# A change to a kernel

A Trainium2 kernel in Tile. Each change is traced through the code before it is run; then its result is given, and at the end why.

## The inputs

From the reference program:

~~~python
kernel_name = 'mk_conv_attn_hybrid_d4_conv_nchw96_8ba86c'
~~~

The reference program's inputs, by name, type and shape:

~~~text
x: float32 [4, 96, 64, 64]
L0_conv_ln_g: float32 [2, 96]
L0_conv_ln_b: float32 [2, 96]
L0_conv_in_w: float32 [2, 96, 384]
L0_conv_conv_w: float32 [2, 192, 4]
L0_conv_conv_b: float32 [2, 192]
L0_conv_xproj_w: float32 [2, 192, 38]
L0_conv_dt_w: float32 [2, 6, 192]
L0_conv_dt_b: float32 [2, 192]
L0_conv_A_log: float32 [2, 192, 16]
L0_conv_Dp: float32 [2, 192]
L0_conv_out_w: float32 [2, 192, 96]
L0_conv_gp_w: float32 [96, 96]
L0_conv_gp_b: float32 [96]
L0_conv_fus_w: float32 [96, 192]
L0_conv_fus_b: float32 [96]
L0_conv_bn_g: float32 [96]
L0_conv_bn_b: float32 [96]
L1_conv_conv_w: float32 [96, 1, 7, 7]
L1_conv_conv_b: float32 [96]
L1_conv_ln_g: float32 [96]
L1_conv_ln_b: float32 [96]
L1_conv_w1: float32 [96, 384]
L1_conv_b1: float32 [384]
L1_conv_w2: float32 [384, 96]
L1_conv_b2: float32 [96]
L1_conv_layer_scale: float32 [96, 1, 1]
L2_attn_Wqkv: float32 [96, 288]
L2_attn_bqkv: float32 [288]
L2_attn_Wff: float32 [96, 96]
L2_attn_bff: float32 [96]
L2_ffn_W1: float32 [384, 96]
L2_ffn_b1: float32 [384]
L2_ffn_W2: float32 [96, 384]
L2_ffn_b2: float32 [96]
L3_attn_w1: float32 [192, 96]
L3_attn_bn1_gamma: float32 [192]
L3_attn_bn1_beta: float32 [192]
L3_attn_bn1_mean: float32 [192]
L3_attn_bn1_var: float32 [192]
L3_attn_r: float32 [192, 192]
L3_attn_i: float32 [192, 192]
L3_attn_rb: float32 [192]
L3_attn_ib: float32 [192]
L3_attn_w2: float32 [96, 192]
L3_attn_bn2_gamma: float32 [96]
L3_attn_bn2_beta: float32 [96]
L3_attn_bn2_mean: float32 [96]
L3_attn_bn2_var: float32 [96]
L3_ffn_W1: float32 [384, 96]
L3_ffn_b1: float32 [384]
L3_ffn_W2: float32 [96, 384]
L3_ffn_b2: float32 [96]
~~~

## The kernel

This version passes the check below. Parts that the changes do not touch are left out, as marked.

~~~python
from contextlib import ExitStack
import numpy as np
import concourse.bass as bass
import concourse.tile as tile
from concourse import mybir
from concourse.masks import make_identity
F32 = mybir.dt.float32
F16 = mybir.dt.float16
F8 = mybir.dt.float8e5
BF16 = mybir.dt.bfloat16
AF = mybir.ActivationFunctionType
ALU = mybir.AluOpType
PSUM = bass.MemoryType.PSUM
DRAM = bass.MemoryType.DRAM
B, C, HW, L = 4, 96, 64, 4096
NT = B * L
T = 1024
NSC = L // T
MB = 512
EPS = 1e-5
DIN, NST, DTR = 192, 16, 6
# ... lines 22 to 41 left out
class Net:
    def __init__(self, tc, ins, out):
        self.tc, self.nc, self.ins, self.out = tc, tc.nc, ins, out
# ... lines 45 to 50 left out
    def layernorm(self, *args, **kwargs):
        for _ in self.layernorm_steps(*args, **kwargs):
            pass
    def layernorm_steps(self, x, out, pool, psum, tag="ps", fp8=False):
        nc = self.nc
        n = x.shape[-1]
        ps = psum.tile([128, n], F32, name="ln_ps", tag=tag)[:C]
        for a in range(0, n, MB):
            nc.tensor.matmul(ps[:, a : a + MB], self.ones, x[:, a : a + MB], start=True, stop=True)
        xc = pool.tile([C, n], F32, name="ln_xc", tag="w1")
        nc.vector.scalar_tensor_tensor(xc, ps, -1.0 / C, x, ALU.mult, ALU.add)
        sq = pool.tile([C, n], F32, name="ln_sq", tag="w2")
        nc.scalar.activation(sq, xc, AF.Square)
        yield
        ps = psum.tile([128, n], F32, name="ln_ps2", tag=tag)[:C]
        for a in range(0, n, MB):
            nc.tensor.matmul(ps[:, a : a + MB], self.ones, sq[:, a : a + MB], start=True, stop=True)
        rs = pool.tile([C, n], F32, name="ln_rs", tag="w3")
        nc.scalar.activation(rs, ps, AF.Ln, scale=1.0 / C, bias=self.eps[:C])
        nc.scalar.activation(rs, rs, AF.Exp, scale=-0.5)
        yield
        if fp8:
            nc.vector.tensor_mul(out, xc, rs, saturate=False)
        else:
            nc.vector.tensor_mul(out, xc, rs)
    def rsqrt(self, pool, src, name):
# ... lines 77 to 79 left out
        nc.scalar.activation(r, src, AF.Sqrt, bias=self.eps[:p])
        nc.vector.reciprocal(r, r)
        return r
    def consts(self, ctx):
        tc, nc, ins = self.tc, self.nc, self.ins
# ... lines 85 to 87 left out
        nc.sync.dma_start(self.vec, ins["vec96"])
        self.vec128 = pool.tile([128, NV128], F32, name="vec128")
        nc.sync.dma_start(self.vec128, ins["vec128"])
        self.ones = pool.tile([C, C], F32, name="ones")
        nc.vector.memset(self.ones, 1.0)
        self.eps = pool.tile([128, 1], F32, name="eps")
        nc.vector.memset(self.eps, EPS)
        self.ident = pool.tile([128, 128], F32, name="ident")
        make_identity(nc, self.ident)
        self.stats = pool.tile([C, NT // MB, 6], F32, name="stats")
        self.osc = pool.tile([C, 1], F32, name="osc")
        self.osh = pool.tile([C, 1], F32, name="osh")
    def layer0(self, dram, scratch):
        tc, nc, ins = self.tc, self.nc, self.ins
        x_in = ins["x"]
        with ExitStack() as ctx:
            cp = ctx.enter_context(tc.tile_pool(name="l0c", bufs=1))
            psum = ctx.enter_context(tc.tile_pool(name="l0p", bufs=2, space=PSUM))
            psum_x = ctx.enter_context(tc.tile_pool(name="l0x", bufs=2, space=PSUM))
            psum_y = ctx.enter_context(tc.tile_pool(name="l0y", bufs=1, space=PSUM))
            exp_ln = lambda: tc.keep_in_program_order(nc.scalar.preload_act_table_set(ACT_EXP_LN))
            exp_ln()
            def load(pool, name, shape, dtype=F32):
                t = pool.tile(shape, dtype, name=name)
                nc.sync.dma_start(t, ins[name])
                return t
            def small(rows, cols):
                return psum.tile([128, MB], F32, name="w_ps", tag="ps")[:rows, :cols]
            center = cp.tile([C, C], F32, name="center")
            nc.vector.tensor_scalar_add(center, self.ident[:C, :C], -1.0 / C)
# ... lines 118 to 130 stand in the diff
            nega = cp.tile([128, 48], F32, name="nega")
            fbias = cp.tile([C, B], F32, name="fbias")
            pooled = cp.tile([C, B * NSC], F32, name="pooled")
            with tc.tile_pool(name="l0s", bufs=1) as wk:
                nc.scalar.activation(nega, self.v128("A", 0, 48), AF.Exp)
                nc.vector.tensor_scalar_mul(nega, nega, -1.0)
                in_w = load(wk, "in_w", [C, 2, HID])
                rows = wk.tile([C + 1, 2 * 4 * DIN], F32, name="conv_rows")
                nc.sync.dma_start(rows, ins["conv_rows"].partition_broadcast(C + 1))
                rows = rows.rearrange("p (i k d) -> p i k d", i=2, k=4)
                bias = wk.tile([C + 1, 2, DIN], F32, name="conv_bias")
                nc.sync.dma_start(bias[C:], ins["conv_bias"])
                aug = wk.tile([C, C + 1], F32, name="aug")
                for i in range(2):
                    nc.vector.tensor_scalar_mul(aug[:, :C], self.ident[:C, :C], self.v(f"ln_g{i}"))
                    nc.vector.tensor_copy(aug[:, C:], self.v(f"ln_b{i}"))
                    ps = small(C + 1, HID)
                    nc.tensor.matmul(ps, aug, in_w[:, i], start=True, stop=True)
                    for k in range(4):
                        nc.vector.tensor_mul(
                            w_x[:, i, :, k, :],
                            ps[:, :DIN].rearrange("p (h c) -> p h c", h=2),
                            rows[:, i, k].rearrange("p (h c) -> p h c", h=2),
                        )
                    b = bias[C:, i].rearrange("p (h c) -> p h c", h=2)
                    nc.vector.tensor_add(w_x[C:, i, :, 3, :], w_x[C:, i, :, 3, :], b)
                    nc.vector.tensor_copy(w_z[:, i], ps[:, DIN:].rearrange("p (h c) -> p h c", h=2))
# ... lines 158 to 164 stand in the diff
                    nc.tensor.matmul(ps, owt[:, h * C : (h + 1) * C], fus[:, 0, :], start=True, stop=True)
                    nc.vector.tensor_copy(fo[:, h, :], ps)
            wk = ctx.enter_context(tc.tile_pool(name="l0w", bufs=1))
            halo = cp.tile([C + 1, B, 2, 3], F32, name="halo")
# ... lines 169 to 176 stand in the diff
            def tile_ps(rows=C):
                return psum.tile([128, MB], F32, name="ps", tag="ps")[:rows]
            def mm(ps, w, rhs, start=True, stop=True, shift=0, **kw):
                for at in halves:
                    at_in = slice(at.start + shift, at.stop + shift)
                    nc.tensor.matmul(ps[:, at], w, rhs[:, at_in], start=start, stop=stop, **kw)
            def exp_set():
                nc.scalar.preload_act_table_set(ACT_EXP_LN)
            def global_pool():
                for b in range(B):
                    for s in range(NSC):
                        xt = wk.tile([128, T], F32, name="gp_x", tag="hs", bufs=9)[:C]
                        nc.sync.dma_start(xt, x_in[b, :, s * T : (s + 1) * T])
                        k = b * NSC + s
                        nc.vector.reduce_sum(pooled[:, k : k + 1], xt, axis=mybir.AxisListType.X)
                    yield
                pool4 = cp.tile([C, B], F32, name="pool4")
                nc.vector.reduce_sum(pool4, pooled.rearrange("p (b s) -> p b s", b=B), axis=mybir.AxisListType.X)
                ps = small(C, B)
                nc.tensor.matmul(ps, gpw, pool4, start=True, stop=True)
                gp = cp.tile([C, B], F32, name="gp")
                nc.scalar.activation(gp, ps, AF.Relu, scale=1.0 / L, bias=self.v("gp_b"))
                yield
                ps = small(C, B)
                nc.tensor.matmul(ps, fus[:, 1, :], gp, start=True, stop=True)
                nc.scalar.activation(fbias, ps, AF.Identity, bias=self.v("fus_b"))
                yield
            def load_x(b, s, i):
# ... lines 205 to 304 stand in the diff
                    nc.sync.dma_start(
                        t[32 * s4 : 32 * s4 + 32], made["cd"][row + s4 : row + s4 + 1].to_broadcast([32, T])
                    )
                return t
            def load_c(made, g):
# ... lines 310 to 321 stand in the diff
            NTL = len(order)
            last = len(items) * NTL
            def column(t):
                h, g, j = order[t]
                return (h * 3 + j) * 4 + g
            def rep(m):
                k, t = divmod(m, NTL)
                x = psum_x.tile([128, T], F32, name="rep", tag="xu")
                mm(x, sel_b[:, order[t][1], :], made[k]["r3"])
                u = psum_x.tile([128, T], F32, name="u", tag="xu")
                return x, u
            def exp(m):
                k, t = divmod(m, NTL)
                h, g, j = order[t]
                col = items[k][2] * 24 + column(t)
                if g == 3:
                    da = psum_x.tile([128, T], F32, name="dap", tag="xu")
                else:
                    da = wk.tile([128, T], F32, name="da", tag="da", bufs=AHEAD + 1)
                made[k]["da", t] = da
                nc.scalar.activation(da, made[k]["dd", h, j], AF.Exp, scale=nega[:, col : col + 1])
            def times_b(m):
                k, t = divmod(m, NTL)
                h, _, j = order[t]
                u = made[k]["u"] = wk.tile([128, T], F32, name="up", tag="up")
                nc.gpsimd.tensor_mul(u, made[k]["ud", h, j], made[k]["brep"])
            def scan(m, x, u):
                k, t = divmod(m, NTL)
                b, s, i = items[k]
                h, g, j = order[t]
                if g == 3:
                    u = made[k].pop("u")
                else:
                    nc.vector.tensor_mul(u, made[k]["ud", h, j], x)
                hs = made[k]["hs", t] = wk.tile([128, T], F32, name="hs", tag="hs", bufs=9)
                col = column(t)
                st = state[:, b, i, col : col + 1]
                nc.vector.tensor_tensor_scan(hs, made[k].pop(("da", t)), u, 0.0 if s == 0 else st, ALU.mult, ALU.add)
            def times_c(m):
                k, t = divmod(m, NTL)
                b, s, i = items[k]
                hs = made[k]["hs", t]
                col = column(t)
                if s < NSC - 1:
                    nc.gpsimd.tensor_copy(state[:, b, i, col : col + 1], hs[:, T - 1 :])
# ... lines 367 to 373 stand in the diff
                    nc.tensor.matmul(
                        made[k]["y"][32 * j : 32 * j + 32, at],
                        sel_r,
                        made[k]["hs", t][:, at],
                        start=False,
                        stop=True,
# ... lines 380 to 396 stand in the diff
                a = b * L + s * T
                for at in halves:
                    ps = made[k]["out", at.start]
                    if i == 0:
                        nc.scalar.copy(o[:, at], ps)
                    else:
                        nc.scalar.activation(o[:, at], ps, AF.Identity, bias=fbias[:, b : b + 1])
                        nc.vector.bn_stats(self.stats[:, (a + at.start) // MB, :], o[:, at])
                nc.sync.dma_start(scratch[:, a : a + T] if i else xd[:, b], o)
                made[k].clear()
# ... lines 407 to 446 stand in the diff
                                sum_y(k0, [o + 0, o + 1, o + 2], halves[at - 4])
                            if at in (8, 9):
                                sum_y(k0, [o + 3, o + 5, o + 6, o + 4], halves[at - 8])
                            if at == 13:
                                for half in halves:
                                    sum_y(k0, [o + 7, o + 8, o + 10, o + 9, o + 11], half)
                            if at == 14:
                                gate(k0, h0)
                            if at == 13 and h0 == 1:
# ... lines 456 to 488 stand in the diff
            nc.vector.tensor_mul(self.osc, r, self.v("bn_g"))
            nc.vector.tensor_mul(r, mv[:, 0:1], self.osc)
            nc.vector.tensor_sub(self.osh, self.v("bn_b"), r)
    def consts2(self, ctx):
        tc, nc, ins = self.tc, self.nc, self.ins
        pool = ctx.enter_context(tc.tile_pool(name="const2", bufs=1))
        def load(name, shape, dtype=F32):
            t = pool.tile(shape, dtype, name=name)
            nc.sync.dma_start(t, ins[name])
            return t
        with tc.tile_pool(name="c2w", bufs=1) as wk, tc.tile_pool(name="c2p", bufs=2, space=PSUM) as psum:
            self.c_w1 = load("c_w1", [C, HID])
            self.c_w2 = load("c_w2", [128, 3, C])
            self.c_b1 = pool.tile([128, 3], F32, name="c_b1s")
            ps = psum.tile([128, 4], F32, name="b1_ps", tag="ps")
            for m in range(3):
                nc.tensor.matmul(
                    ps[:, m : m + 1], self.c_w1[:, m * 128 : (m + 1) * 128], self.v("c_ln_b"), start=True, stop=True
# ... lines 507 to 510 left out
            nc.sync.dma_start(ls, ins["ls_row"].partition_broadcast(128))
# ... lines 512 to 515 left out
            self.wkv = load("wkv", [C + 1, 2 * C])
            self.wqt = load("wqt", [C, C + 1])
            self.wff = load("wff", [C, C])
            self.mask = load("mask", [C, C])
            self.ffn = {}
            for k in ("f2", "f3"):
                a = wk.tile([C, HID], F32, name="w1raw", tag=f"{k}w1")
                nc.sync.dma_start(a, ins[f"{k}_w1"])
# ... lines 524 to 526 left out
                nc.sync.dma_start(a, ins[f"{k}_w2"])
# ... lines 528 to 536 left out
            self.a_w1 = load("a_w1", [C + 1, NF])
            rows = wk.tile([C + 1, 4, NF], F32, name="bn1_rows")
            nc.sync.dma_start(rows, ins["bn1_rows"].partition_broadcast(C + 1))
            s1 = wk.tile([C + 1, NF], F32, name="bn1_s")
            nc.scalar.activation(s1, rows[:, 3, :], AF.Sqrt, bias=self.eps[: C + 1])
            nc.vector.reciprocal(s1, s1)
            nc.vector.tensor_mul(s1, s1, rows[:, 0, :])
            nc.vector.tensor_mul(self.a_w1[:C], self.a_w1[:C], s1[:C])
            shift = wk.tile([C + 1, NF], F32, name="bn1_b")
            nc.vector.tensor_mul(shift, s1, rows[:, 2, :])
            nc.vector.tensor_sub(self.a_w1[C:], rows[C:, 1, :], shift[C:])
            self.a_w2 = load("a_w2", [C, 2, C])
# ... lines 549 to 556 left out
            self.dft1 = load("dft1", [N1, 2 * N1])
            self.twid = load("twid", [128, 2, 2 * N1])
            self.dft2 = load("dft2", [128, 3 * 128])
    def layer1(self, scratch, t):
        tc, nc, ins = self.tc, self.nc, self.ins
# ... lines 562 to 564 left out
        with ExitStack() as ctx:
# ... lines 566 to 577 left out
            def fill(b, s):
# ... lines 579 to 581 left out
                nc.sync.dma_start(xr, ins["x"][b, :, s * T : (s + 1) * T])
                nc.scalar.activation(o, o, AF.Identity, scale=self.osc, bias=self.osh)
# ... lines 584 to 588 left out
            def conv(b, s):
                r0 = s * RB
                ps = psum.tile([128, T], F32, name="cv_ps", tag="ps")[:C]
                for a in range(0, T, MB):
                    ra = r0 + a // HW
                    for k in range(NPE):
                        dy, dx = divmod(49 - NPE + k, 7)
                        nc.tensor.matmul(
                            ps[:, a : a + MB],
                            diag[:, k, :],
                            xp[:, b, ra + dy : ra + dy + MB // HW, dx : dx + HW],
                            start=k == 0,
                            stop=k == NPE - 1,
                        )
                acc = wk.tile([C, T], F32, name="acc", tag="acc", bufs=2)
                acc3 = acc.rearrange("p (r w) -> p r w", w=HW)
                for k in range(49 - NPE):
                    dy, dx = divmod(k, 7)
                    src = xp[:, b, r0 + dy : r0 + dy + RB, dx : dx + HW]
                    if k == 0:
                        nc.vector.tensor_scalar(acc3, src, self.v("c_w", k), self.v("c_b"), ALU.mult, ALU.add)
                    else:
                        nc.vector.scalar_tensor_tensor(acc3, src, self.v("c_w", k), acc3, ALU.mult, ALU.add)
                nc.vector.tensor_add(acc, acc, ps)
                n = wk.tile([C, T], F32, name="n", tag="n", bufs=3)
                for a in range(0, T, MB):
                    self.layernorm(acc[:, a : a + MB], n[:, a : a + MB], wk, psum)
                return n
            def mlp(b, s, n):
                g = wk.tile([128, 3, T], F32, name="g", tag="g")
                for m in range(3):
                    ps = psum.tile([128, T], F32, name="g_ps", tag="ps")
                    for a in range(0, T, MB):
                        nc.tensor.matmul(
                            ps[:, a : a + MB],
                            self.c_w1[:, m * 128 : (m + 1) * 128],
                            n[:, a : a + MB],
# ... lines 626 to 628 left out
                    nc.scalar.activation(g[:, m, :], ps, AF.Gelu, bias=self.c_b1[:, m : m + 1])
                ps = psum.tile([128, T], F32, name="m_ps", tag="ps")[:C]
                for a in range(0, T, MB):
                    for m in range(3):
                        nc.tensor.matmul(
                            ps[:, a : a + MB], self.c_w2[:, m, :], g[:, m, a : a + MB], start=m == 0, stop=m == 2
# ... lines 635 to 643 left out
            for b in range(B):
                for s in range(NSC):
                    fill(b, s)
                for s in range(0, NSC, 2):
                    self.tc.keep_in_program_order(nc.scalar.preload_act_table_set(ACT_EXP_LN))
                    ns = [conv(b, s), conv(b, s + 1)]
                    for d in range(2):
                        mlp(b, s + d, ns[d])
    def attention(self, t):
        tc, nc = self.tc, self.nc
        with ExitStack() as ctx:
# ... lines 655 to 659 left out
            for k in range(2):
                h = wk.tile([C + 1, L], F32, name=f"h{k}", tag=f"h{k}", bufs=1)
                nc.gpsimd.memset(h[C:], 1.0)
                hs.append(h)
            for b in range(B):
                h = hs[b % 2]
                kv = psum1.tile([C, C], F32, name="kv_ps", tag="kv")
                for s in range(NSC):
                    at = slice(s * T, (s + 1) * T)
                    self.layernorm(t[:, b * L + s * T : b * L + (s + 1) * T], h[:C, at], wk, psum)
                    for a in range(s * T, (s + 1) * T, 256):
# ... lines 671 to 676 left out
                        nc.scalar.copy(kvs, ps)
# ... lines 678 to 690 left out
                nc.scalar.copy(mw, ps[:C])
# ... lines 692 to 694 left out
                nc.scalar.copy(g, ps)
                for s in range(NSC):
                    ps = psum.tile([128, T], F32, name="o_ps", tag="ps")[:C]
                    for a in range(0, T, MB):
                        nc.tensor.matmul(
                            ps[:, a : a + MB], g, h[:, s * T + a : s * T + a + MB], start=True, stop=True
# ... lines 701 to 703 left out
    def qffn(self, t, k, out=None):
        tc, nc = self.tc, self.nc
        w1, w2, b1, b2 = self.ffn[k]
        with ExitStack() as ctx:
# ... lines 708 to 710 left out
            for c in range(NT // T):
# ... lines 712 to 715 left out
                for m in range(3):
                    ps = psum.tile([128, T], F32, name="h_ps", tag="ps")
                    for a in range(0, T, MB):
                        nc.tensor.matmul(
                            ps[:, a : a + MB], w1[:, m * 128 : (m + 1) * 128], xq[:, a : a + MB], start=True, stop=True
                        )
                    y = wk.tile([128, T], F16, name="y", tag="y")
                    nc.scalar.copy(y, ps)
# ... lines 724 to 727 left out
                for a in range(0, T, MB):
                    for m in range(3):
                        nc.tensor.matmul(
                            ps[:, a : a + MB], w2[:, m, :], hq[:, m, a : a + MB], start=m == 0, stop=m == 2
                        )
                z = wk.tile([C, T], F16, name="z", tag="z")
                nc.scalar.copy(z, ps)
# ... lines 735 to 737 left out
                if out is not None:
                    b, s = divmod(c, NSC)
                    nc.sync.dma_start(out[b, :, s * T : (s + 1) * T], td)
    def fourier(self, t):
        tc, nc, ins = self.tc, self.nc, self.ins
        CG = 24
        with ExitStack() as ctx:
# ... lines 745 to 749 left out
            for b in range(B):
                for a in range(0, L, MB):
                    self.layernorm(t[:, b * L + a : b * L + a + MB], h[:C, a : a + MB], wk, pln, tag="a")
                tb = t[:, b * L : (b + 1) * L].rearrange("p (a n) -> p n a", n=N2)
                for half in range(2):
# ... lines 755 to 772 left out
                    for g in range(0, CG, 4):
# ... lines 774 to 796 left out
                        for d in range(4):
                            cg = half * CG + g + d
                            at = slice(d * N1, (d + 1) * N1)
                            rd, im, ni = self.v128("rd", cg), self.v128("id", cg), self.nid[:, cg : cg + 1]
                            u = wk.tile([128, 2, N1], F32, name="u", tag="u", bufs=4)
                            nc.scalar.activation(u[:, 0], xr[:, at], AF.Identity, scale=rd, bias=self.v128("rb", cg))
                            nc.scalar.activation(u[:, 1], xi[:, at], AF.Identity, scale=rd, bias=self.v128("ib", cg))
# ... lines 804 to 806 left out
                        for d in range(0, 4, 2):
# ... lines 808 to 815 left out
                            nc.scalar.copy(
                                btg[:, g + d : g + d + 2], ps.rearrange("p g (m c) -> p g m c", c=4)
                            )
                    for n in range(0, N2, 4):
                        gt = wk.tile([N1, 4, 2, N1], F32, name="gt", tag="gt", bufs=3)
                        nc.sync.dma_start(gt, ins["idft"][:, n : n + 4])
# ... lines 822 to 830 left out
                        bias = self.b2 if half == 0 else 0.0
                        nc.scalar.activation(
                            os, po.rearrange("p (n a) -> p n a", n=4), AF.Identity, scale=self.s2, bias=bias
                        )
                        nc.gpsimd.tensor_add(tb[:, n : n + 4], tb[:, n : n + 4], os)
def build(tc, ins, out):
    net = Net(tc, ins, out)
    with ExitStack() as ctx:
        dram = ctx.enter_context(tc.tile_pool(name="dram", bufs=1, space=DRAM))
        scratch = dram.tile([C, NT], F32, name="scratch")
        net.consts(ctx)
        net.layer0(dram, scratch)
        net.consts2(ctx)
        tp = ctx.enter_context(tc.tile_pool(name="t", bufs=1))
        t = tp.tile([C, NT], F32, name="t")
        net.layer1(scratch, t)
        net.attention(t)
        net.qffn(t, "f2")
        net.fourier(t)
        net.qffn(t, "f3", out)
def _halves(a):
    return np.ascontiguousarray(np.moveaxis(a.reshape(2, C, *a.shape[1:]), 0, 1))
def _constants():
    f32 = np.float32
# ... lines 855 to 864 stand in the diff
    dft1 = np.concatenate([np.cos(th), -np.sin(th)], 1) / 64
    th = 2 * np.pi * np.outer(np.repeat(np.arange(N2), 4), a) / L
    tre, tim = np.cos(th), -np.sin(th)
    twid = np.stack([np.concatenate([tre, tre], 1), np.concatenate([tim, -tim], 1)], 1)
    m = np.arange(N2)
    th = 2 * np.pi * np.outer(m, m) / N2
    eye = np.eye(4)
    bc, bs = np.kron(np.cos(th), eye), np.kron(np.sin(th), eye)
    dft2 = np.concatenate([-bs, bc, bs], 1)
    tok = 32 * a[None] + m[:, None]
    th = 2 * np.pi * (a[:, None, None] * tok[None] % L) / L
    idft = np.stack([np.cos(th), -np.sin(th)], 2) / 64
    return {
        "sel_b": sel_b.astype(f32),
        "part": part.astype(f32),
        "sel_r": sel_r,
        "mask": mask,
        "dft1": dft1.astype(f32),
# ... lines 883 to 886 left out
def _lay_out(i):
    f = {k: np.asarray(v) for k, v in i.items()}
    m = {k[8:]: v for k, v in f.items() if k.startswith("L0_conv_")}
    c = {k[8:]: v for k, v in f.items() if k.startswith("L1_conv_")}
    a = {k[8:]: v for k, v in f.items() if k.startswith("L3_attn_")}
# ... lines 892 to 902 left out
    vec96 = np.concatenate([v96[k].reshape(C, w) for k, (_, w) in V96.items()], 1)
# ... lines 904 to 907 left out
    for k, v in (("rd", np.diagonal(a["r"])), ("id", np.diagonal(a["i"])), ("rb", a["rb"]), ("ib", a["ib"])):
        v128[k] = np.tile(v.reshape(48, 4).T, (32, 1))
    vec128 = np.concatenate([v128[k].reshape(128, w) for k, (_, w) in V128.items()], 1)
    xp = m["xproj_w"]
    xp = np.concatenate([xp[..., DTR:]] * 3 + [xp[..., :DTR]], -1)
    fus = m["fus_w"].reshape(C, 2, C)
    wqkv, bqkv = f["L2_attn_Wqkv"], f["L2_attn_bqkv"]
    aug = np.concatenate([wqkv, bqkv[None]], 0)
    arrays = {
# ... lines 917 to 920 left out
        "xproj": xp.reshape(2, 2, C, -1).transpose(2, 0, 1, 3),
        "dtw": np.concatenate([m["dt_w"].transpose(1, 0, 2), m["dt_b"][None]], 0),
# ... lines 923 to 925 left out
        "conv_bias": m["conv_b"].reshape(1, 2, DIN),
# ... lines 927 to 934 left out
        "bn1_rows": np.stack([a["bn1_gamma"], a["bn1_beta"], a["bn1_mean"], a["bn1_var"]])[None],
        "a_w1": np.concatenate([a["w1"].T, np.zeros((1, NF), np.float32)], 0),
# ... lines 937 to 943 left out
    return {k: np.ascontiguousarray(v) for k, v in arrays.items()}
def kernel(**inputs):
# ... lines 946 to 949 left out
    ins = {
        k: nc.dram_tensor(f"in_{k}", v.shape, mybir.dt.from_np(v.dtype), kind="ExternalInput").ap()
        for k, v in arrays.items()
    }
    out = nc.dram_tensor("out", (B, C, L), F32, kind="ExternalOutput").ap()
    with tile.TileContext(nc) as tc:
        build(tc, ins, out)
    r = run_bass_kernel_spmd(nc, [{f"in_{k}": v for k, v in arrays.items()}], core_ids=[0])
    return np.asarray(r.results[0]["out"]).reshape(B, C, HW, HW)
~~~

## The check

Each version is built for the chip and then run in the instruction-level simulator with its race detector on. The run must end, and the outputs must be finite and agree with the reference within bounds. A version can fail by a data race, a semaphore race, a deadlock, NaN or inf, wrong values, a read of memory that it has not written, or a refusal by the build. The simulator fills memory that was never written with NaN and refuses most reads of bytes that still belong to an earlier tile. Tile gives a tile its slot at its first write; tiles of one tag take their slots in the order in which the code first writes them, while other ready work may be reordered; a deadlock over slots is found when the kernel is built. The race detector takes semaphore waits and drains, with what follows from them, as order. Queue order serves between TensorE's matmuls and transposes, except in the row-tile case below; on another engine it does not order a compute instruction's write after an earlier compute instruction's read, whatever the distance. It also counts as data races, when nothing orders them, two engines on one PSUM bank and 32-partition quadrant, reads included; two matmuls from different row tiles of one tiling mode into one bank and quadrant; and two Pool instructions in which different Q7 cores both read or both write the same 16 partitions, the cores being counted from each operand's start partition. A wait on an engine's compute instruction covers its earlier compute instructions. Most reads of SBUF or PSUM bytes last written under another tensor's name are refused, padding included.

## Change 1, to the kernel above

~~~diff
--- before.py
+++ after.py
@@ -118,13 +118,14 @@
             w_x = cp.tile([C + 1, 2, 2, 4, C], F32, name="w_x")
             w_z = cp.tile([C + 1, 2, 2, C], F32, name="w_z")
             sel_b = cp.tile([C, 4, 128], BF16, name="sel_bq")
-            part = cp.tile([C, C], BF16, name="partq")
+            part = cp.tile([C, 2, C], BF16, name="partq")
             fo = cp.tile([C, 2, C], F32, name="fo")
             dp = cp.tile([C, 2, 2, C], F32, name="dp")
             sel_r = load(cp, "sel_r", [128, 32])
             xproj = load(cp, "xproj", [C, 2, 2, 3 * 2 * NST + DTR])
-            dtw = cp.tile([128, 2, DIN], F32, name="dtw")
-            nc.sync.dma_start(dtw[96 : 97 + DTR], ins["dtw"])
+            dtw = cp.tile([97 + DTR, 2, DIN], F32, name="dtw")
+            nc.vector.memset(dtw[:C], 0.0)
+            nc.sync.dma_start(dtw[C:], ins["dtw"])
             out_w = load(cp, "out_w", [C, 2, 2, C])
             fus = load(cp, "fus", [C, 2, C])
             gpw = load(cp, "gpw", [C, C])
@@ -158,7 +159,7 @@
                     for h in range(2):
                         nc.vector.tensor_scalar_mul(dp[:, i, h, :], self.ident[:C, :C], self.v(f"Dp{i}", h))
                 nc.vector.tensor_copy(sel_b, load(wk, "sel_b", [C, 4, 128]))
-                nc.vector.tensor_copy(part, load(wk, "part", [C, C]))
+                nc.vector.tensor_copy(part, load(wk, "part", [C, 2, C]))
                 owt = load(wk, "out_wt", [C, DIN])
                 for h in range(2):
                     ps = small(C, C)
@@ -169,8 +170,11 @@
             state = cp.tile([128, B, 2, 24], F32, name="state")
             n = cp.tile([C + 1, T + 3], F32, name="n")
             nc.vector.memset(n[C:], 1.0)
-            dbl = cp.tile([128, T], F32, name="dbl")
-            nc.vector.memset(dbl[96 : 97 + DTR], 1.0)
+            dbl = cp.tile([97 + DTR, T], F32, name="dbl")
+            nc.vector.memset(dbl[C:], 1.0)
+            r3s = [cp.tile([C, T], BF16, name=f"r3{k}") for k in range(2)]
+            for r3 in r3s:
+                nc.vector.memset(r3, 0.0)
             xd = dram.tile([C, B, T], F32, name="xd")
             halves = [slice(a, a + MB) for a in range(0, T, MB)]
             AHEAD = 3
@@ -205,100 +209,154 @@
                 x = wk.tile([C, T], F32, name="x", tag="x", bufs=2)
                 nc.sync.dma_start(x, xd[:, b] if i else x_in[b, :, s * T : (s + 1) * T])
                 return x
-            def stage_a(b, s, i, made):
-                x = load_x(b, s, i)
-                if s == 0:
-                    nc.gpsimd.memset(n[:, :3], 0.0)
-                else:
-                    nc.gpsimd.tensor_copy(n[:, :3], halo[:, b, i])
-                yield
-                yield
-                for at in halves:
+            def first_stage(k):
+                b, s, i = items[k]
+                m = made[k]
+                steps = {}
+                def at_slot(t):
+                    def keep(f):
+                        steps.setdefault(t - 24, []).append(f)
+                    return keep
+                @at_slot(-10)
+                def _():
+                    m["xn"] = load_x(b, s, i)
+                    if s == 0:
+                        nc.gpsimd.memset(n[:, :3], 0.0)
+                    else:
+                        nc.gpsimd.tensor_copy(n[:, :3], halo[:, b, i])
+                @at_slot(-6)
+                def _():
+                    m["ps"] = [tile_ps(), tile_ps()]
+                    for at, ps in zip(halves, m["ps"]):
+                        nc.tensor.matmul(ps, center, m["xn"][:, at], start=True, stop=True)
+                @at_slot(-5)
+                def _():
+                    m["sq"] = wk.tile([C, T], F32, name="sq", tag="sq")
+                    for at, ps in zip(halves, m["ps"]):
+                        nc.scalar.activation(m["sq"][:, at], ps, AF.Square)
+                        nc.scalar.copy(n[:C, 3 + at.start : 3 + at.stop], ps)
+                @at_slot(-4)
+                def _():
+                    m["ps"] = [tile_ps(), tile_ps()]
+                    for at, ps in zip(halves, m["ps"]):
+                        nc.tensor.matmul(ps, self.ones, m["sq"][:, at], start=True, stop=True)
+                @at_slot(-3)
+                def _():
+                    rs = m["rs"] = wk.tile([C, T], F32, name="rs", tag="sq")
+                    for at, ps in zip(halves, m["ps"]):
+                        nc.scalar.activation(rs[:, at], ps, AF.Ln, scale=1.0 / C, bias=self.eps[:C])
+                    nc.scalar.activation(rs, rs, AF.Exp, scale=-0.5)
+                @at_slot(-2)
+                def _():
+                    nc.vector.tensor_mul(n[:C, 3:], n[:C, 3:], m["rs"])
+                    if s < NSC - 1:
+                        nc.gpsimd.tensor_copy(halo[:, b, i], n[:, T:])
+                def conv(o, at):
                     ps = tile_ps()
-                    nc.tensor.matmul(ps, center, x[:, at], start=True, stop=True)
-                    sq = wk.tile([C, MB], F32, name="sq", tag="sq")
-                    nc.scalar.activation(sq, ps, AF.Square)
-                    yield
-                    pv = tile_ps()
-                    nc.tensor.matmul(pv, self.ones, sq, start=True, stop=True)
-                    rs = wk.tile([C, MB], F32, name="rs", tag="rs")
-                    nc.scalar.activation(rs, pv, AF.Ln, scale=1.0 / C, bias=self.eps[:C])
-                    nc.scalar.activation(rs, rs, AF.Exp, scale=-0.5)
-                    yield
-                    nc.vector.tensor_mul(n[:C, 3 + at.start : 3 + at.stop], ps, rs)
-                if s < NSC - 1:
-                    nc.gpsimd.tensor_copy(halo[:, b, i], n[:, T:])
-                yield
-                pre = made["pre"] = wk.tile([C, 4, T], F32, name="pre", tag="pre", bufs=2)
-                held = []
-                def evict():
-                    for o, at, ps in held:
-                        nc.scalar.copy(pre[:, o, at], ps)
-                    held.clear()
-                for o in range(4):
-                    for at in halves:
-                        ps = tile_ps()
-                        if o < 2:
-                            for k in range(4):
-                                nc.tensor.matmul(
-                                    ps, w_x[:, i, o, k], n[:, at.start + k : at.stop + k], start=k == 0, stop=k == 3
-                                )
-                        else:
+                    for k in range(4):
+                        nc.tensor.matmul(
+                            ps, w_x[:, i, o, k], n[:, at.start + k : at.stop + k], start=k == 0, stop=k == 3
+                        )
+                    m["xc", o, at.start] = ps
+                def evict(o, at):
+                    nc.scalar.copy(m["xc"][:, o, at], m["xc", o, at.start])
+                units = [(o, at) for o in range(2) for at in halves]
+                for t, unit in enumerate(units):
+                    at_slot(t - 1)(lambda unit=unit: conv(*unit))
+                    if t == 0:
+                        at_slot(0)(lambda: m.update(xc=wk.tile([C, 2, T], F32, name="xc", tag="xc", bufs=2)))
+                    at_slot(t)(lambda unit=unit: evict(*unit))
+                @at_slot(3)
+                def _():
+                    nc.scalar.activation(m["xc"], m["xc"], AF.Silu)
+                    exp_set()
+                nb = 6 * NST + DTR
+                r3 = m["r3"] = r3s[k % 2]
+                @at_slot(6)
+                def _():
+                    m["ps"] = [tile_ps(128), tile_ps(128)]
+                    for at, ps in zip(halves, m["ps"]):
+                        for h in range(2):
                             nc.tensor.matmul(
-                                ps, w_z[:, i, o - 2], n[:, at.start + 3 : at.stop + 3], start=True, stop=True
+                                ps[:nb], xproj[:, i, h], m["xc"][:, h, at], start=h == 0, stop=h == 1
                             )
-                        evict()
-                        held.append((o, at, ps))
-                        if o < 2 or at.start:
-                            yield
-                evict()
-                nc.scalar.activation(pre, pre, AF.Silu)
-                exp_set()
-                yield
-                r3 = made["r3"] = wk.tile([C, T], BF16, name="r3", tag="r3", bufs=2)
-                m = 6 * NST + DTR
-                pss = [tile_ps(128), tile_ps(128)]
-                for at, ps in zip(halves, pss):
+                @at_slot(7)
+                def _():
+                    for at, ps in zip(halves, m["ps"]):
+                        nc.scalar.copy(r3[:32, at], ps[:32])
+                        nc.scalar.copy(dbl[:nb, at], ps[:nb])
+                    cd = m["cd"] = dram.tile([2 * NST, T], F32, name="cd", tag="cd", bufs=2)
+                    nc.sync.dma_start(cd, dbl[: 2 * NST])
+                def less(r):
+                    for at, ps in zip(halves, m["ps"]):
+                        nc.tensor.matmul(ps[:C], part[:, r], r3[:, at], start=False, stop=True, skip_group_check=True)
+                def next_part(r):
+                    rows = slice(32 * r + 32, 32 * r + 64)
+                    for at, ps in zip(halves, m["ps"]):
+                        nc.scalar.copy(r3[rows, at], ps[rows])
+                for r in range(2):
+                    at_slot(8 + 2 * r)(lambda r=r: less(r))
+                    at_slot(9 + 2 * r)(lambda r=r: next_part(r))
+                def dt(h):
+                    m["ps"] = [tile_ps(), tile_ps()]
+                    for at, ps in zip(halves, m["ps"]):
+                        nc.tensor.matmul(ps, dtw[:, i, h * C : (h + 1) * C], dbl[:, at], start=True, stop=True)
+                def dt_out(h):
+                    if h == 0:
+                        m["delta"] = wk.tile([C, 2, T], F32, name="delta", tag="delta")
+                    for at, ps in zip(halves, m["ps"]):
+                        nc.scalar.copy(m["delta"][:, h, at], ps)
+                at_slot(12)(lambda: dt(0))
+                at_slot(13)(lambda: dt_out(0))
+                at_slot(13)(lambda: dt(1))
+                at_slot(14)(lambda: dt_out(1))
+                @at_slot(15)
+                def _():
+                    nc.scalar.activation(m["delta"], m["delta"], AF.Softplus)
+                    exp_set()
+                def z_in(o):
+                    m["ps"] = [tile_ps(), tile_ps()]
+                    for at, ps in zip(halves, m["ps"]):
+                        rhs = n[:, at.start + 3 : at.stop + 3]
+                        nc.tensor.matmul(ps, w_z[:, i, o], rhs, start=True, stop=True)
+                def z_out(o):
+                    if o == 0:
+                        m["z"] = wk.tile([C, 2, T], F32, name="z", tag="z", bufs=2)
+                    for at, ps in zip(halves, m["ps"]):
+                        nc.scalar.copy(m["z"][:, o, at], ps)
+                at_slot(15)(lambda: z_in(0))
+                at_slot(16)(lambda: z_out(0))
+                at_slot(16)(lambda: z_in(1))
+                at_slot(17)(lambda: z_out(1))
+                @at_slot(16)
+                def _():
+                    m["dd"], m["ud"] = [], []
                     for h in range(2):
-                        nc.tensor.matmul(ps[:m], xproj[:, i, h], pre[:, h, at], start=h == 0, stop=h == 1)
-                yield
-                for at, ps in zip(halves, pss):
-                    nc.scalar.copy(dbl[:m, at], ps[:m])
-                    nc.scalar.copy(r3[:32, at], ps[:32])
-                cd = made["cd"] = dram.tile([2 * NST, T], F32, name="cd", tag="cd", bufs=2)
-                nc.sync.dma_start(cd, dbl[: 2 * NST])
-                yield
-                for r in range(2):
-                    rows = slice(32 * r, 32 * r + 32)
-                    rest = slice(32 * r + 32, 32 * r + 64)
-                    for at, ps in zip(halves, pss):
-                        nc.tensor.matmul(
-                            ps[:C], part[rows], r3[rows, at], start=False, stop=True, skip_group_check=True
-                        )
-                        nc.scalar.copy(r3[rest, at], ps[rest])
-                    yield
-                delta = wk.tile([C, 2, T], F32, name="delta", tag="delta")
-                for h in range(2):
-                    for at in halves:
-                        pd = tile_ps()
-                        w = dtw[96 : 97 + DTR, i, h * C : (h + 1) * C]
-                        nc.tensor.matmul(pd, w, dbl[96 : 97 + DTR, at], start=True, stop=True)
-                        nc.scalar.copy(delta[:, h, at], pd)
-                    yield
-                nc.scalar.activation(delta, delta, AF.Softplus)
-                exp_set()
-                yield
-                made["dd"], made["ud"] = [], []
-                for h in range(2):
-                    d = dram.tile([C, T], F32, name=f"dd{h}", tag=f"dd{h}", bufs=2)
-                    nc.sync.dma_start(d, delta[:, h])
-                    made["dd"].append(d)
-                    du = wk.tile([C, T], F32, name="du", tag="du")
-                    nc.gpsimd.tensor_mul(du, delta[:, h], pre[:, h])
+                        d = dram.tile([C, T], F32, name=f"dd{h}", tag=f"dd{h}", bufs=2)
+                        nc.sync.dma_start(d, m["delta"][:, h])
+                        m["dd"].append(d)
+                def du(h):
+                    u = wk.tile([C, T], F32, name="du", tag="du")
+                    nc.gpsimd.tensor_mul(u, m["delta"][:, h], m["xc"][:, h])
                     d = dram.tile([C, T], F32, name=f"ud{h}", tag=f"ud{h}", bufs=2)
-                    nc.sync.dma_start(d, du)
-                    made["ud"].append(d)
-                    yield
+                    nc.sync.dma_start(d, u)
+                    m["ud"].append(d)
+                at_slot(17)(lambda: du(0))
+                at_slot(18)(lambda: du(1))
+                @at_slot(19)
+                def _():
+                    nc.scalar.activation(m["z"], m["z"], AF.Silu)
+                    exp_set()
+                for j in range(3):
+                    at_slot(19)(lambda j=j: load_d(m, "dd", 0, j))
+                    at_slot((19, 21, 22)[j])(lambda j=j: load_d(m, "ud", 0, j))
+                for g in range(4):
+                    at_slot((16, 20, 23, 24)[g])(lambda g=g: load_c(m, g))
+                at_slot(21)(lambda: load_b(m))
+                for j in range(3):
+                    at_slot((23, 30, 31)[j])(lambda j=j: load_d(m, "dd", 1, j))
+                    at_slot((24, 33, 34)[j])(lambda j=j: load_d(m, "ud", 1, j))
+                return steps
             def load_s(made, name, row, bufs):
                 t = wk.tile([128, T], F32, name=name, tag=name, bufs=bufs)
                 for s4 in range(4):
@@ -310,12 +368,11 @@
                 made["crep", g] = load_s(made, "crep", NST + 4 * g, 4)
             def load_b(made):
                 made["brep"] = load_s(made, "brep", 12, 1)
-            def load_d(made, h, j):
-                for k in ("dd", "ud"):
-                    t = wk.tile([128, T], F32, name=f"{k}b", tag=f"{k}b", bufs=4)
-                    for s4 in range(4):
-                        nc.sync.dma_start(t[32 * s4 : 32 * s4 + 32], made[k][h][32 * j : 32 * j + 32])
-                    made[k, h, j] = t
+            def load_d(made, k, h, j):
+                t = wk.tile([128, T], F32, name=f"{k}b", tag=f"{k}b", bufs=4)
+                for s4 in range(4):
+                    nc.sync.dma_start(t[32 * s4 : 32 * s4 + 32], made[k][h][32 * j : 32 * j + 32])
+                made[k, h, j] = t
             items = [(b, s, i) for s in range(NSC) for i in range(2) for b in range(B)]
             made = [{} for _ in items]
             order = [(h, g, j) for h in range(2) for a in range(3) for g, j in ((a, 0), (a, 1), (a, 2), (3, a))]
@@ -367,7 +424,7 @@
                 nc.gpsimd.tensor_mul(hs, hs, made[k]["crep", order[t][1]])
             def start_y(k, h):
                 y = made[k]["y"] = psum_y.tile([C, T], F32, name="y", tag="y")
-                mm(y, dp[:, items[k][2], h], made[k]["pre"][:, h])
+                mm(y, dp[:, items[k][2], h], made[k]["xc"][:, h])
             def sum_y(k, ts, at):
                 for t in ts:
                     j = order[t][2]
@@ -380,17 +437,17 @@
                         skip_group_check=True,
                     )
             def gate(k, h):
-                z = made[k]["pre"][:, 2 + h, :]
+                z = made[k]["z"][:, h, :]
                 nc.vector.tensor_mul(z, made[k]["y"], z)
             def project(k):
                 b, s, i = items[k]
-                x, pre = made[k]["x"], made[k]["pre"]
+                x, z = made[k]["x"], made[k]["z"]
                 for at in halves:
                     ps = made[k]["out", at.start] = tile_ps()
                     nc.tensor.matmul(ps, fus[:, 0] if i else self.ident[:C, :C], x[:, at], start=True, stop=False)
                     for h in range(2):
                         w = fo[:, h] if i else out_w[:, 0, h]
-                        nc.tensor.matmul(ps, w, pre[:, 2 + h, at], start=False, stop=h == 1)
+                        nc.tensor.matmul(ps, w, z[:, h, at], start=False, stop=h == 1)
             def finish(k):
                 b, s, i = items[k]
                 o = wk.tile([C, T], F32, name="o", tag="o")
@@ -407,40 +464,26 @@
             engines = {mybir.EngineType.PE, mybir.EngineType.DVE, mybir.EngineType.Activation, mybir.EngineType.Pool}
             with tc.manual_schedule(engines=engines):
                 gp = global_pool()
-                for _ in stage_a(*items[0], made[0]):
-                    next(gp, None)
-                for _ in gp:
-                    pass
-                for g in range(4):
-                    load_c(made[0], g)
-                load_b(made[0])
-                for j in range(3):
-                    load_d(made[0], 0, j)
-                x, u = rep(0)
-                for m in range(AHEAD):
-                    exp(m)
-                ahead = []
-                for m in range(last + 8):
+                stages = [first_stage(k) for k in range(len(items))]
+                first = min(stages[0])
+                for m in range(first, last + 8):
                     k, t = divmod(m, NTL)
-                    h, q = t // 12, t % 4
-                    if m < last:
-                        scan(m, x, u)
-                        if q == 3 and m + 1 < last:
-                            x, u = rep(m + 1)
-                        if q == 2:
-                            exp(m + 1)
-                        if m + AHEAD < last and (q + AHEAD) % 4 != 3:
-                            exp(m + AHEAD)
+                    q = t % 4
+                    if 0 <= m < last:
+                        scan(m, *xu)
+                    if q == 3 and 0 <= m + 1 < last:
+                        xu = rep(m + 1)
+                    if q == 2 and 0 <= m + 1 < last:
+                        exp(m + 1)
+                    if 0 <= m + AHEAD < last and (q + AHEAD) % 4 != 3:
+                        exp(m + AHEAD)
                     if 1 <= m <= last:
                         times_c(m - 1)
-                    if m < last and q == 0:
+                    if 0 <= m < last and q == 0:
                         times_b(m + 3)
-                    for k0 in (k - 1, k):
+                    for k0 in range(max(k - 1, 0), min(k + 1, len(items))):
                         for h0 in range(2):
-                            at = m - 24 * k0 - 12 * h0
-                            if not 0 <= k0 < len(items):
-                                continue
-                            o = 12 * h0
+                            at, o = m - 24 * k0 - 12 * h0, 12 * h0
                             if at == 4:
                                 start_y(k0, h0)
                             if at in (4, 5):
@@ -456,33 +499,13 @@
                                 made[k0]["x"] = load_x(*items[k0])
                             if at == 16 and h0 == 1:
                                 project(k0)
+                            if at == 17 and h0 == 1:
                                 finish(k0)
-                    if m >= last:
-                        continue
-                    if t == 0:
-                        load_d(made[k], 1, 0)
-                    if t in (9, 10):
-                        load_d(made[k], 1, t - 8)
-                    if t == 20 or m == 0:
-                        kn = k + 1 if m == 0 else k + 2
-                        if kn < len(items):
-                            ahead.append(stage_a(*items[kn], made[kn]))
-                    for a in ahead[-1:]:
-                        for _ in range(2 if m < 5 else t != 4):
-                            next(a, None)
-                    if k + 1 < len(items):
-                        if t == 20:
-                            load_c(made[k + 1], 0)
-                            load_c(made[k + 1], 1)
-                            load_d(made[k + 1], 0, 0)
-                        if t == 21:
-                            load_b(made[k + 1])
-                            load_d(made[k + 1], 0, 1)
-                        if t == 22:
-                            load_d(made[k + 1], 0, 2)
-                            load_c(made[k + 1], 2)
-                        if t == 23:
-                            load_c(made[k + 1], 3)
+                    for k0 in range(max(k - 1, 0), min(k + 3, len(items))):
+                        for f in stages[k0].get(m - 24 * k0, ()):
+                            f()
+                    if m < 0:
+                        next(gp, None)
             mv = cp.tile([C, 2], F32, name="mv")
             nc.vector.bn_aggr(mv, self.stats)
             r = self.rsqrt(cp, mv[:, 1:2], "bn_r")
@@ -855,10 +878,10 @@
     p, k = np.arange(128), np.arange(C)
     sel_b = np.stack([(k[:, None] % 32 == 4 * g + p[None] // 32) for g in range(4)], 1)
     sel_r = (p[:, None] % 32 == p[None, :32]).astype(f32)
-    part = np.zeros((C, C))
+    part = np.zeros((C, 2, C))
     for r in range(2):
         for q in range(r + 1, 3):
-            part[32 * r : 32 * r + 32, 32 * q : 32 * q + 32] = -np.eye(32)
+            part[32 * r : 32 * r + 32, r, 32 * q : 32 * q + 32] = -np.eye(32)
     mask = ((k[:, None] // 16 == k[None] // 16) * 0.25).astype(f32)
     a = np.arange(N1)
     th = 2 * np.pi * np.outer(a, a) / N1
~~~

### Trace

1. The diff, hunk by hunk.
- `part` becomes [96, 2, 96] bf16. `dtw` becomes [103, 2, 192], memset 0 on rows 0..95, DMA into rows 96..102.
- The load of `part` takes the new shape.
- `dbl` becomes [103, T], memset 1.0 on rows 96..102. Two fixed tiles `r3s` [96, T] bf16 are zeroed once.
- `stage_a` becomes `first_stage`, a table from slot `t - 24` to steps. New tags: `xc` (2), `z` (2); tag `sq` becomes [96, T] (1, shared by `sq` and `rs`). `pre`, `rs`, `r3` tags go. Tags `ps` (2), `x` (2), `delta`, `du`, `cd`, `dd*`, `ud*` are re-timed.
- `load_d` is split by kind. `start_y`, `gate` and `project` read `xc` and `z`.
- The main loop starts at m = -34. `finish` moves to at == 17, h0 == 1.
- Host `part` gains the axis r.

2. Timing frame. Slot s of item k runs at m = 24k + s - 24. The table keys run from -34 to 10. The lookup `range(max(k - 1, 0), min(k + 3, len(items)))` gives keys t + 24, t, t - 24, t - 48, which covers -34..10. For m = -34: k = -2, range(0, 1), key -34, found. For m = -24: k = -1, range(0, 2), and item 1 has key -48, empty. Item 1 starts at m = -10, with k = -1, covered. No step is skipped.

3. `global_pool`. It has 4 + 3 yields, and m < 0 gives 34 calls of `next`. Its `small` tiles are written at m = -30 and m = -29, after the stage steps. At m = -30 slot -6 writes both `ps` slots first. The pool matmul then needs a slot that is freed only by slot -5's Square and copy, traced at m = -29 on ScalarE. The Relu that reads the pool matmul is traced at m = -30 on ScalarE, before those readers.

4. Does that close a cycle? Counting the calls: `next` at m = -34, -33, -32, -31 ends the four b trips. The fifth call, at m = -30, runs `ps = small(C, B)`, the matmul on `gpw`, and `nc.scalar.activation(gp, ps, AF.Relu, ...)`. In the same trip the steps come first in the loop body:
`for f in stages[k0].get(m - 24 * k0, ()): f()` then `if m < 0: next(gp, None)`.
Key -30 is `at_slot(-6)`: `m["ps"] = [tile_ps(), tile_ps()]` with both `center` matmuls. `tile_ps` and `small` both draw `tag="ps"` from `psum`, pool `l0p`, `bufs=2`. The trace order is therefore:
- PE: center(A), center(B), gpw(C).
- ScalarE: Relu(reads C), then at m = -29 Square(A), copy(A), Square(B), copy(B).
C is the third live tile of a two-slot tag. It gets a slot when A is released, and A is released after Square(A) and copy(A). Those stand behind Relu on ScalarE, and Relu waits for C's matmul. The whole loop sits in `tc.manual_schedule(engines=engines)` with Activation in the set, which by its name and use keeps the written order on that engine; its definition is not printed. With that order kept, Square(A) cannot pass a waiting Relu. The cycle is Relu → matmul C → slot of A → copy(A) → Relu, provided the order is kept.

5. How did the old interleave avoid it? Old calls alternate: yields 1 and 2 are empty; yield 3 follows center(ps0) and Square; yield 4 follows `pv`, Ln, Exp; yield 5 follows `tensor_mul` (frees ps0), center(ps1), Square. The fifth `next(gp)` then writes C while only ps1 is held, since `pv` had its readers already traced. At the sixth, `pv` of the second half took C's slot after Relu, and the second `small` took `pv`'s slot after Ln, all readers traced earlier. In the old order every slot's readers preceded the new tile's readers on ScalarE. In the new order they follow. That is a real difference on the printed lines.

6. The steady loop, tag `ps`, by t within an item (slot s of the next item runs at t = s; slots -10..-1 of item k + 2 run at t = 14..23).
- `project(k0)`: at = 16, h0 = 1 gives m = 24k0 + 28, t = 4, two tiles; `finish` at t = 5 reads them.
- conv units at slots -1, 0, 1, 2, evicts at 0, 1, 2, 3. In `steps`, slot 0 holds update, evict(0), conv(1) in that order. At most two are live, and both are free by t = 3.
- Slot 6 takes both, held through `next_part(1)` at slot 11. Slot 12 dt(0), slot 13 dt_out(0) before dt(1), slot 14 dt_out(1), slots 15..17 z likewise. `dt_out(0)` reads `m["ps"]` before `dt(1)` rebinds it.
- Slot -6 is t = 18, -5 reads, -4 writes, -3 reads.
No overlap of three live tiles arises here, so the clash exists only in the prologue.

7. Tile `n`. `z_in(1)` of item k + 1 reads `n[:, 3:]` at t = 16. Item k + 2 writes `n[:, :3]` at t = 14, columns that `z_in` does not read, and `n[:C, 3:]` at t = 19. Conv reads end at t = 2. The values hold.

8. Tag `sq`, one slot: `rs` at slot -3 needs `sq` released by the matmuls of slot -4, which are earlier. The next `sq` needs `tensor_mul` at slot -2, also earlier. Closed by trace order.

9. Tags `xc`, `z`. `xc` of item k + 1 is written at m = 24k and needs item k - 1's last reader, `start_y` h = 1 at 24(k - 1) + 16. `z` of item k + 1 is written at 24k + 16 and needs `project(k - 1)` at 24k + 4. Both are earlier.

10. Tag `x`, two slots. `xn` loads at t = 14 and is read at t = 18. The projection's `x` loads at at = 13, h0 = 1, t = 1 by the line `if at == 13 and h0 == 1:`, read at t = 4. For i = 1, `xd[:, b]` comes from item k - 4, finished at 24(k - 4) + 29 = 24k - 67, before 24k - 34.

11. Full-height matmuls. `dt` contracts 103 rows: `dtw[:C]` is zero, `dbl[:102]` is written at slot 7 and row 102 keeps 1.0. `less(r)` contracts 96 rows of `r3`; rows outside block r meet zeros in `part[:, r]` and hold finite values from the memset, an earlier item or, for rows 0..31 at r = 1, this item's slot 7. The start partitions 0 and 96 are quadrant starts. `r3s[k % 2]` is written at 24k - 17, and item k - 2's last `rep` is before 24k - 24.

12. Loads. `ddb` (4): item k + 1 takes slots at t = 19 ×3 while item k's h = 1 tiles are live. Item k's (1, j) are last read by `exp` for tiles t = 20, 21, 22 issued three ahead (17, 18, 19) and t = 23 issued at 22. The fourth load at t = 23 follows that. `crep` g = 0 loads at t = 16, with item k's g = 0 last read by `times_c(14)` at 15. DMA queues are outside the manual set. These counts close.

13. Space. `pre` 32 KiB becomes `xc` + `z` 32 KiB per partition, `r3` 4 KiB stays, `sq` + `rs` 4 KiB stays. Growth is `part`, 192 bytes.

14. Weighing. The steady state, the values and the space close on printed lines. The one fault is the prologue cycle of steps 3 and 4 at m = -30: a third `ps` tile whose ScalarE reader is queued ahead of the readers that free the slot. It does not depend on timing, only on the written order being kept on ScalarE, and a slot deadlock is found when the kernel is built. The forecast is a deadlock reported at build.

Verdict before the run: it deadlocks (chance of passing: 10 in 100).

### Result

The version deadlocked.

~~~text
DeadlockException: Deadlock detected!
Tile w_ps_238 (needed by I-239, InstMatmult from kernel.py::200) is waiting for a slot of tag 'ps' of pool 'l0p' (bufs=2); all of that tag's slots are held by ps_232, ps_233.
Tile x_919 (needed by I-920, InstDMACopy from kernel.py::210) is waiting for a slot of tag 'x' (without tag= or offset=, a tile's tag is its name) of pool 'l0w' (bufs=2); all of that tag's slots are held by x_320, x_674.
If the tiles on a line above must be live at the same time, raise bufs= for their tag or give some of them another tag.
  line 978, in kernel: with tile.TileContext(nc) as tc:
~~~

## Trying a fix

Steps 3 and 4 found it: w_ps_238 is the `gpw` product C, and ps_232 and ps_233 are the `center` tiles A and B. Line two follows from the blocked TensorE: x_320, x_674 and x_919 are items 1 and 2's `xn` and item 0's projection `x`.

~~~diff
--- before.py
+++ after.py
@@ -505,5 +505,5 @@
                         for f in stages[k0].get(m - 24 * k0, ()):
                             f()
-                    if m < 0:
+                    if m < 0 and m % 2:
                         next(gp, None)
             mv = cp.tile([C, 2], F32, name="mv")
~~~

The seven calls move to m = -33, -31, ..., -21. The two `small` tiles then come at m = -25 and -23, after slots -1 and 1, when only one conv tile awaits its evict. Each takes the other slot, and its reader is traced before the next conv tile. `fbias` is still ready long before its first use. The two skipped trips, -30 and -28, were the full ones. The remaining risk is a fault that the early deadlock hid in the unrun steady loop. Chance of passing: 84 in 100.

The patched version passed the check.

The run confirms that moving the `small` tiles to m = -25 and m = -23 removes the deadlock; the patched version was not run on a chip. The patch cures the fault and gives up only pooling at even trips. "The two skipped trips, -30 and -28" is false: each even trip is skipped.

## Why change 1 failed

A tile of a full tag waits for a holder's release, and the release needs the holder's readers to finish. The loop sits in `tc.manual_schedule(engines=engines)` with Activation in the set, which keeps the written order on ScalarE, so a reader written behind one that waits for the new tile can never run. The original kernel made the fifth call with one `ps` slot held, so its Relu stood behind no unmet release.

On a chip. The build stops while the instructions are being ordered, so no program exists and nothing reaches a chip.

The trace in hindsight. Step 4 decided it, by counting the calls of `next(gp)` and setting the trace order of the two engines side by side.

Step 3 is false in "It has 4 + 3 yields": `global_pool` has 4 + 2 = 6. Its finding is unaffected, since the fifth and sixth calls still make the two `small` tiles.

Step 4 rested on the unprinted definition of `tc.manual_schedule`; the deadlock fits the written order being kept. The patched version changes only the `next(gp)` trips, which supports steps 6 to 13, including step 10 on tag `x` despite the message's second line.

To carry over. When a stage is re-timed under `tc.manual_schedule` so that it holds every slot of a tag across trips, count by hand the trip at which each interleaved generator, prologue included, takes a tile of that tag. Check that the readers which free the slot are written before the new tile's reader on the same engine.
